# A change to a kernel

A Trainium2 kernel in raw Bass. Each change is traced through the code before it is run; then its result is given, and at the end why.

## The inputs

From the reference program:

~~~python
kernel_name = 'mk_gnn_ffn_d2_gnn_r8_c04f3a'
~~~

The reference program's inputs, by name, type and shape:

~~~text
x: float32 [1250, 768]
src: int32 [20000]
dst: int32 [20000]
L0_gnn_W0: float32 [768, 768]
L0_gnn_al0: float32 [12, 64]
L0_gnn_ar0: float32 [12, 64]
L0_gnn_b0: float32 [768]
L0_gnn_W1: float32 [768, 768]
L0_gnn_al1: float32 [12, 64]
L0_gnn_ar1: float32 [12, 64]
L0_gnn_b1: float32 [768]
L0_gnn_W2: float32 [768, 768]
L0_gnn_al2: float32 [1, 768]
L0_gnn_ar2: float32 [1, 768]
L0_gnn_b2: float32 [768]
L0_ffn_router_w: float32 [8, 768]
L0_ffn_w1: float32 [8, 256, 768]
L0_ffn_w2: float32 [8, 768, 256]
L1_gnn_W1: float32 [768, 2048]
L1_gnn_a1_src: float32 [4, 512]
L1_gnn_a1_dst: float32 [4, 512]
L1_gnn_b1: float32 [2048]
L1_gnn_W2: float32 [2048, 768]
L1_gnn_a2_src: float32 [1, 768]
L1_gnn_a2_dst: float32 [1, 768]
L1_gnn_b2: float32 [768]
L1_ffn_Wg: float32 [768, 8]
L1_ffn_W1: float32 [8, 768, 384]
L1_ffn_b1: float32 [8, 384]
L1_ffn_W2: float32 [8, 384, 768]
L1_ffn_b2: float32 [8, 768]
~~~

## The kernel

This version passes the check below. Parts that the changes do not touch are left out, as marked.

~~~python
from contextlib import ExitStack
import numpy as np
import concourse.bass as bass
from concourse import mybir
F32 = mybir.dt.float32
BF16 = mybir.dt.bfloat16
I16 = mybir.dt.int16
I32 = mybir.dt.int32
ALU = mybir.AluOpType
ACT = mybir.ActivationFunctionType
AX = mybir.AxisListType
N = 1250
P = 125
T = N // P
HALF = N // 2
HT = T // 2
E = 20000
EP = 125
PER = 4
GROUPS = E // (PER * EP)
C = 768
CK = C // 128
# ... lines 23 to 31 left out
SLOPE = 0.2
ST = 128
# ... lines 34 to 46 left out
STREAM, STREAM_TO = 3, 7
BEHIND = 4
KEEP_AT, BACK_AT, FINISH_AT_BLOCK, REUSE_AT = 4, 7, 6, 11
TURN_BANK, BACK_BANK = 7, 6
# ... lines 51 to 70 left out
class Step:
    def __init__(self, eng, sem):
        self.eng, self.sem, self.base, self.k = eng, sem, 0, 0
    def add(self, instruction):
        instruction.then_inc(self.sem, 1)
        self.k += 1
    def wait(self):
        self.eng.wait_ge(self.sem, self.base + self.k)
    def enter(self, i, per_round):
        self.kept = self.base + self.k
        self.base, self.k, self.per = self.kept + i * per_round, 0, per_round
    def leave(self, rounds):
        assert self.k == self.per, (self.k, self.per)
        self.base, self.k = self.kept + rounds * self.per, 0
class Gat:
    def __init__(self, name, heads, width, k_tiles, prep, spill, add_z, signals, before):
        self.inner = before if before is not None and before.batched else None
        self.name, self.H, self.D, self.KT = name, heads, width, k_tiles
        self.F = heads * width
        self.K = k_tiles * 128
# ... lines 91 to 106 stand in the diff
        laid = heads - own
        of_rest = [n - (u == 0) for u, n in enumerate(of)]
        of_dma = of_rest if own else of
        told = 0 if heads == 1 else 1
        self.totals = dict(
            w_in=[48, 64] if spill else [16] * 2, v_in=self.vectors, scored=T, x_in=[16 * HT * (not spill and self.inner is None)] * 2, x_free=T, half_prep=T, mid=T, prepped=T, tp_ready=G * T, xt_ready=G * T,
            zp_ready=NC * T, z_ready=NC * T, ones=1, spilled=[16 * HT * spill] * 2, elt_ready=3 * told, elt_sb=3 * told, scaled=1, el_out=16 * told,
            elb_in=[16 * n for n in of_rest], r_ready=heads, rt_ready=laid, rt_sb=laid, r_out=[16 * n for n in of_dma],
# ... lines 115 to 120 stand in the diff
        self.since = {k: [0, 0] if isinstance(v, list) else 0 for k, v in self.totals.items()}
        if before is not None:
# ... lines 123 to 130 left out
        self.w_in = signals["w_in"]
        self.v_in = signals["v_in"]
        self.scored = signals["scored"]
        self.scaled = signals["scaled"]
        self.relued = signals["relued"]
# ... lines 136 to 141 stand in the diff
        self.r2_in = signals["r2_in"]
        self.x_in = signals["x_in"]
# ... lines 144 to 147 left out
        self.tp_ready = signals["tp_ready"]
# ... lines 149 to 151 left out
        self.ones = signals["ones"]
# ... lines 153 to 170 left out
class Moe:
    def __init__(self, name, inner, balanced, bias, sem, yg_in, yg_free, before):
        self.name, self.I, self.IC, self.balanced, self.bias = name, inner, inner // 128, balanced, bias
# ... lines 174 to 179 left out
        self.tp_ready = s("tp_ready")
# ... lines 181 to 197 left out
        self.w_in = s("w_in", 2)
# ... lines 199 to 204 left out
        self.loads = 48 if bias else 32
        self.yg_in, self.yg_free, self.before = yg_in, yg_free, before
        self.y_done = s("y_done")
        self.stored = s("stored")
def graph_transformer(nc, A, out):
    ctx = ExitStack()
    with ctx:
        sems = []
        def sem(name):
            s = ctx.enter_context(nc.semaphore(name))
            sems.append(s)
            return s
        def sb(name, shape, dt=F32):
# ... lines 218 to 222 left out
        elr = sb("elr", [P, T * 24])
# ... lines 224 to 230 left out
        def carve(at, parts, width):
            assert at + width <= ARENA, (at, width)
            return arena[0:parts, at:at + width]
        P_AT, P_W = 0, 12500
        Z_AT, Z_W = P_AT + P_W, 10260
# ... lines 236 to 246 left out
        banks = [psum[:, i * 512:(i + 1) * 512] for i in range(8)]
        def dram(name, shape, dt=F32):
# ... lines 249 to 258 left out
        signals = dict(
            w_in=[sem("w_in0"), sem("w_in1")],
            v_in=sem("v_in"),
# ... lines 262 to 267 left out
            scored=sem("scored"),
            relued=sem("relued"),
# ... lines 270 to 275 stand in the diff
            r2_in=[sem("r2_in0"), sem("r2_in1")],
            x_in=[sem("x_in0"), sem("x_in1")],
# ... lines 278 to 281 left out
            tp_ready=sem("tp_ready"),
# ... lines 283 to 285 left out
            ones=sem("ones"),
# ... lines 287 to 305 left out
        layers = []
# ... lines 307 to 316 left out
        for n, L in enumerate(layers):
            L.W, L.al, L.ar = [(A["L0_gnn_W0"], A["L0_gnn_al0"], A["L0_gnn_ar0"]),
                               (A["L0_gnn_W1"], A["L0_gnn_al1"], A["L0_gnn_ar1"]),
                               (A["L0_gnn_W2"], A["L0_gnn_al2"], A["L0_gnn_ar2"]),
                               (A["L1_gnn_W1"], A["L1_gnn_a1_src"], A["L1_gnn_a1_dst"]),
                               (A["L1_gnn_W2"], A["L1_gnn_a2_src"], A["L1_gnn_a2_dst"])][n]
# ... lines 323 to 329 stand in the diff
                at = YG_AT + YG * C
            else:
# ... lines 332 to 350 left out
            if L.batched:
# ... lines 352 to 357 left out
                at += 4 * HALF
                L.rb2 = [carve(at + u * N, P, N) for u in range(2)]
# ... lines 360 to 366 stand in the diff
                L.row = [L.rb[0][:, r, :] for r in range(2)]
                L.e = [carve(at + u * HALF, P, HALF) for u in range(2)]
                at += 2 * HALF
                L.m = [carve(at + u * HALF, P, HALF) for u in range(2)]
                at += 2 * HALF
            if L.H > 1:
                L.junk = carve(at, P, HALF).bitcast(BF16)
                at += HALF
                width = HT * 64 if L.batched else L.D
# ... lines 376 to 491 left out
        tab = carve(at + 120, 1, 4 * T).bitcast(I32)
# ... lines 493 to 510 left out
        MAX_STEPS = [0, 1, 3, 4, 6, 7, 9, 10, 12, 13]
        ROWS_AT = 15
# ... lines 513 to 518 stand in the diff
            e.nop(nofuse=True)
        def graph_sync(e):
            e.dma_start(ident[:, :], A["ident"]).then_inc(gs["in"], 16)
            e.dma_start(iota, over(A["nodes"])).then_inc(gs["in"], 16)
            e.dma_start(lim, A["group_limits"]).then_inc(gs["in"], 16)
            e.dma_start(spread[:, :], A["spread"]).then_inc(gs["in"], 16)
            for j, name in enumerate(("dst", "src")):
# ... lines 526 to 536 stand in the diff
        def load_residual(e, L, M):
            e.wait_ge(L.r_ready, L.since["r_ready"] + 1)
            e.dma_start(M.wr, M.router.rearrange("(k p) e -> p k e", p=128)).then_inc(M.c_in, 16)
            e.dma_start(M.rbias, over(M.raw_bias)).then_inc(M.c_in, 16)
            e.dma_start(M.lanes, over(A["lanes"])).then_inc(M.c_in, 16)
            e.dma_start(M.order, over(A["order"])).then_inc(M.c_in, 16)
            e.dma_start(M.steps, over(A["steps"])).then_inc(M.c_in, 16)
            e.dma_start(M.node, A["node_ids"]).then_inc(M.c_in, 16)
            e.dma_start(M.lower, A["before"]).then_inc(M.c_in, 16)
            if M.bias:
                e.dma_start(M.b1, A["L1_b1"]).then_inc(M.c_in, 16)
            with e.Fori(0, HT) as i:
                for u in range(2):
# ... lines 550 to 555 stand in the diff
                    e.wait_ge(L.tp_ready, L.since["tp_ready"] + len(L.groups) * (t - 1))
                e.dma_start(L.xin[t % 2], by_tile(L.src)[:, t, :]).then_inc(L.x_in[t % 2], 16)
# ... lines 558 to 563 stand in the diff
                with e.Fori(1 if L.late else 0, HT) as i:
                    for u in range(2):
                        t = 2 * i + u
                        e.wait_ge(L.x_free, L.since["x_free"] + t + 1)
                        e.dma_start(L.xin[u], by_tile(L.src)[:, t, :]).then_inc(L.x_in[u], 16)
# ... lines 569 to 606 left out
            def load_z(h, u):
                e.dma_start(L.zh[u][:, :, 0:L.D], by_tile(z_heads[h, :, :])).then_inc(L.z_in[u], 16)
# ... lines 609 to 625 left out
            if L.spill:
                for u in range(2):
                    e.wait_ge(L.spilled[u], L.since["spilled"][u] + 16 * HT)
                e.wait_ge(L.ones, L.since["ones"] + 1)
# ... lines 630 to 649 left out
        def moe_sync(e, M, following):
# ... lines 651 to 656 left out
            def load_piece(k, lo, hi):
                rows = slice(k * 128, (k + 1) * 128)
                e.dma_start(following.w_sb[:, k, lo:hi], following.W[rows, lo:hi]).then_inc(following.w_in[k // 3], 16)
# ... lines 660 to 714 left out
        def begin_late(e, L, following):
# ... lines 716 to 718 left out
            for u in range(2):
                e.wait_ge(L.stored[u], L.since["stored"][u] + 16 * (HT * (L.H - 2) + 1))
                e.dma_start(following.xin[u][:, 0:done], by_tile(following.src)[:, u, 0:done]).then_inc(following.x_in[u], 16)
            e.wait_ge(L.p_ready, L.since["p_ready"] + 4 + 2 * T * L.H)
            e.dma_start(following.xbias, over(following.src_bias)).then_inc(following.v_in, 16)
        def gat_to_gat(e, L, following):
# ... lines 725 to 734 left out
            if following.inner is None:
                previous_stored(e, L)
            gat_sync(e, following)
# ... lines 738 to 746 stand in the diff
            p_is_free(e, layers[2])
            moe_sync(e, moes[0], layers[3])
            gat_sync(e, layers[3])
# ... lines 750 to 752 left out
        def gat_gpsimd(e, L):
            def store(h):
                for half in range(2):
                    for d in range(HT):
# ... lines 757 to 760 left out
                        e.dma_start(by_tile(L.dst)[:, j, bass.ds(h * L.D, L.D)],
                                    L.og[j % 2][:, 0:L.D]).then_inc(L.stored[j % 2], 16)
# ... lines 763 to 766 left out
        def moe_gpsimd(e, M):
            e.wait_ge(y_clear, 16 * (MAX_TILES - MIN_TILES))
            e.wait_ge(M.c_in, 128 if M.bias else 112)
# ... lines 770 to 773 left out
            e.tensor_copy(M.rows, M.list[:, 0:1]).then_inc(M.rows_ready, 1)
# ... lines 775 to 777 left out
            with e.Fori(0, n) as g:
                e.wait_ge(M.xg_in, 16 * g + 16)
                apart(e)
                e.tensor_copy(M.rows, M.list[:, bass.ds(g + 1, 1)]).then_inc(M.rows_ready, 1)
# ... lines 782 to 801 left out
        def _(e):
            e.sem_inc(gs["oh"], PER * GROUPS)
            e.sem_inc(gs["used"], PER * GROUPS + PER)
            L = layers[0]
            e.sem_inc(L.x_free, 2)
            e.sem_inc(L.p_free, 2)
            e.sem_inc(L.p_ready, 4)
            e.sem_inc(L.scored, 2)
            e.sem_inc(L.out_done, 2)
            with e.Fori(MIN_TILES, MAX_TILES) as g:
                e.dma_start(y_rows.rearrange("(g p) f -> p g f", p=ST)[:, g, :], A["no_outputs"]).then_inc(y_clear, 16)
            for M in moes:
                e.sem_inc(M.xt_ready, 3)
                for u in range(2):
                    e.sem_inc(M.xn_out[u], 16)
                e.sem_inc(M.y_sb, 1)
                e.sem_inc(M.h_sb, 1)
                e.sem_inc(M.y_out, 16)
# ... lines 820 to 825 left out
        def graph_begin(e):
# ... lines 827 to 834 left out
            e.transpose(banks[7][0:2 * T, 0:GROUPS], rng, ident[0:GROUPS, 0:GROUPS]).then_inc(gs["ranges_t"], 1)
            e.wait_ge(gs["ranges"], 2)
# ... lines 837 to 848 stand in the diff
                e.wait_ge(gs["blk_sb"], b)
            for c, (_, w) in enumerate(cuts):
# ... lines 851 to 879 left out
        def gat_tensor(e, L):
            G, NC = len(L.groups), len(L.chunks)
            def transposes(t, u):
                e.wait_ge(L.prepped, L.since["prepped"] + t + 1)
                for g, (k0, n) in enumerate(L.groups):
# ... lines 885 to 888 left out
                    ins.then_inc(L.tp_ready, 1)
            def project(t, u, chunks=range(NC)):
                e.wait_ge(L.xt_ready, L.since["xt_ready"] + 2 + G * (t + 1))
                for c in chunks:
                    at, w = L.chunks[c]
                    bank = banks[2 + (u * NC + c) % L.ring]
                    e.wait_ge(L.z_ready, L.since["z_ready"] + RING - L.ring + NC * t + c + 1)
                    for k in range(L.KT):
                        ins = e.matmul(bank[0:P, 0:w], L.xt[u][:, k, :], L.w_sb[:, k, at:at + w],
                                       start=(k == 0), stop=(k == L.KT - 1))
                        if c == 0 and k == 0:
                            ins.then_inc(L.x_free, 1)
# ... lines 901 to 910 stand in the diff
                        graph_block(e, b, *told)
                    if b >= 1:
                        e.wait_ge(gs["at_sb"], 3 * b)
                        transposes(b - 1, (b - 1) % 2)
# ... lines 915 to 920 stand in the diff
                        graph_turn(e, b, 0)
                    if b + 1 < T:
                        told = graph_span(e, b + 1)
# ... lines 924 to 935 left out
            def project_first():
# ... lines 937 to 939 left out
                for part in range(2):
                    if part == 1:
                        e.wait_ge(L.w_in[1], L.since["w_in"][1] + 16)
# ... lines 943 to 950 left out
            def both(t, u, last):
                if not (last and u == 1):
                    transposes(t + 1, 1 - u)
                if L.late and isinstance(t, int) and t == 0:
                    project_first()
                else:
                    project(t, u)
            def spread_el(tiles):
                for t in tiles:
                    e.wait_ge(L.scored, L.since["scored"] + 2 + t + 1)
                    ins = e.matmul(banks[5 + t // 4][0:P, (t % 4) * P:(t % 4 + 1) * P], L.elr[:, t, 0:1].to_broadcast([P, P]),
                                   ident[0:P, 0:P], start=True, stop=True)
                ins.then_inc(L.el_spread, 1)
# ... lines 964 to 977 left out
            if L.late:
                for u in range(2):
                    both(u, u, False)
# ... lines 981 to 991 stand in the diff
                both(T - 1, 1, True)
                spread_el(range(8, T))
            for g in range(3 if L.H > 1 else 0):
                if g == 0:
                    e.wait_ge(L.scored, L.since["scored"] + 2 + T)
# ... lines 997 to 1002 left out
            def turn_r(h, u):
# ... lines 1004 to 1007 left out
                bank = banks[3 if isinstance(h, int) and h == 0 else TURN_BANK if L.batched else 0]
                e.transpose(bank[0:2 * T, 0:P], small[0:P, 64 + u * 2 * T:64 + (u + 1) * 2 * T], ident[0:P, 0:P]).then_inc(L.rt_ready, 1)
# ... lines 1010 to 1077 left out
            def batched_head(h, u, first, last):
                for j in range(2 * T):
# ... lines 1080 to 1097 left out
                        turn_r(h + 1, 1 - u)
                    if j >= BEHIND:
# ... lines 1100 to 1105 stand in the diff
            spread_r(1)
            if L.batched:
# ... lines 1108 to 1128 left out
        def turn_nodes(e, M, t):
            if t == 0:
                e.wait_ge(M.c_in, 128 if M.bias else 112)
            e.wait_ge(M.prepped, t + 1)
            for g in range(2):
# ... lines 1134 to 1137 left out
                ins.then_inc(M.tp_ready, 1)
            if t > 0:
                route_nodes(e, M, t - 1)
        def moe_tensor(e, M):
# ... lines 1142 to 1161 left out
            def expert(x, u, i):
                e.wait_ge(M.w_in[u], M.loads * (i + 1))
# ... lines 1164 to 1186 left out
        def _(e):
# ... lines 1188 to 1190 left out
            for n in range(3, 5):
                gat_tensor(e, layers[n])
            moe_tensor(e, moes[1])
# ... lines 1194 to 1199 stand in the diff
                e.wait_ge(gs["bias"], b - 1)
            for c, (at, w) in enumerate(cuts):
                ins = e.activation(a_blk[b % 2][:, at:at + w], banks[4 + c][0:P, 0:w], ACT.Copy)
            ins.then_inc(gs["blk_sb"], 1)
        def keep_turned(e, b, g):
            e.wait_ge(gs["at_ready"], 3 * b + g + 1)
            n = min(4, T - 4 * g)
            e.activation(AT[:, 4 * g:4 * g + n, b * P:(b + 1) * P],
                         banks[TURN_BANKS[g]][0:P, 0:n * P].rearrange("p (s d) -> p s d", s=n),
                         ACT.Copy).then_inc(gs["at_sb"], 1)
        def gat_scalar(e, L):
            G, NC = len(L.groups), len(L.chunks)
            if L is layers[0]:
                e.sem_inc(L.xt_ready, 2)
                e.sem_inc(L.z_ready, RING)
                e.sem_inc(L.e_ready, 2)
            def mid(t, u):
                e.wait_ge(L.half_prep, L.since["half_prep"] + t + 1)
                if L.prep == "ln":
# ... lines 1219 to 1221 left out
            def turned(t, u):
                for g, (k0, n) in enumerate(L.groups):
                    e.wait_ge(L.tp_ready, L.since["tp_ready"] + G * t + g + 1)
                    e.activation(L.xt[u][:, k0:k0 + n, :], banks[g % 2][:, 0:n * P].rearrange("p (k n) -> p k n", k=n),
                                 ACT.Copy).then_inc(L.xt_ready, 1)
# ... lines 1227 to 1232 stand in the diff
                        e.wait_ge(L.scored, L.since["scored"] + t + 1)
                    if L.spill and c == 1 and isinstance(i, int) and i == 0:
# ... lines 1235 to 1240 left out
                    if L.batched:
                        o = L.z[:, t, at // 64:(at + w) // 64, 0:64]
                        s = bank[0:P, 0:w].rearrange("p (h f) -> p h f", f=64)
                    elif L.spill:
# ... lines 1245 to 1250 stand in the diff
                    e.wait_ge(L.z_ready, L.since["z_ready"] + RING + NC * (t + 1))
                    e.dma_start(z_heads[1:L.H, :, :].rearrange("h (t p) f -> p t h f", p=P)[:, t, :, :],
# ... lines 1253 to 1258 stand in the diff
                        mid(b, b % 2)
                    if b >= 1:
# ... lines 1261 to 1266 left out
                        keep(b - 2, b % 2, None, [1])
                    if b < T:
# ... lines 1269 to 1274 stand in the diff
                turned(0, 0)
            def around(i):
# ... lines 1277 to 1293 left out
            for g in range(3 if L.H > 1 else 0):
                n = min(4, T - 4 * g)
# ... lines 1296 to 1301 stand in the diff
                for u in range(2):
                    e.wait_ge(L.spilled[u], L.since["spilled"][u] + 16 * HT)
            def copy_row1(half):
# ... lines 1305 to 1307 left out
                e.activation(L.row[0][:, at + 4 * P:at + HALF], banks[4 + 2 * half][0:P, 0:P], ACT.Copy).then_inc(L.row1_sb, 1)
# ... lines 1309 to 1316 left out
            def rows(h, u):
                e.wait_ge(L.rt_ready, L.since["rt_ready"] + h + L.batched)
                bank = banks[3 if isinstance(h, int) and h == 0 else TURN_BANK if L.batched else 0]
                e.activation(L.rt[u], bank[0:2 * T, 0:P], ACT.Copy).then_inc(L.rt_sb, 1)
            def exps(h, u, i, js):
                for j in js:
# ... lines 1323 to 1326 left out
                    e.activation(L.e[j % 2], L.m[j % 2], ACT.Exp, bias=L.el2[:, s, bass.ds(h, 1)]).then_inc(L.e_ready, 1)
            def relu(h, u, i, j):
# ... lines 1329 to 1334 left out
                e.activation(L.r2[half][0:P, s % 3, :], L.erb[u][:, half * HALF:(half + 1) * HALF], ACT.Relu,
                             bias=L.el8[:, s, bass.ds(h, 1)], scale=1.0 - SLOPE).then_inc(L.relued, 1)
            def exponentials(h, j):
                half, s = j // T, j % T
                if vector_block(h, j):
                    e.wait_ge(L.added, L.since["added"] + heads_before(h, ADDS, ADDS + MORE) + moved_before(h) + of_vector(h, j) + 1)
                    src = L.ex[j % 4]
                else:
                    e.wait_ge(L.t_ready, L.since["t_ready"] + heads_before(h, TURNS, TURNS - MORE) - moved_before(h) + j - of_vector(h, j) + 1)
                    src = block_exponents(j)
                e.wait_ge(L.p_ready, L.since["p_ready"] + 2 * T * h + j + 1)
                apart(e)
                e.activation(L.ex[j % 4], src, ACT.Exp, bias=L.el2[:, s, bass.ds(h, 1)]).then_inc(L.e_ready, 1)
# ... lines 1348 to 1393 left out
        def moe_scalar(e, M):
# ... lines 1395 to 1419 left out
            def expert(x):
                lo, hi = span(e, M, x)
                with e.Fori(lo, hi) as g:
# ... lines 1423 to 1428 left out
                    for ci in range(M.IC):
                        src = banks[6][:, ci * ST:(ci + 1) * ST]
# ... lines 1431 to 1450 left out
        def graph_begin_vector(e, st):
# ... lines 1452 to 1486 left out
            e.tensor_copy(tab, tab_f).then_inc(gs["ranges"], 1)
# ... lines 1488 to 1499 left out
        def graph_bias(e, b):
            e.wait_ge(gs["blk_sb"], b + 1)
            e.tensor_scalar(MB[:, b, :], a_blk[b % 2], 0.0, NONE, ALU.is_equal, ALU.mult).then_inc(gs["bias"], 1)
        def add_loops(e):
            for t in range(T):
                e.tensor_tensor(AT[:, t, t * P:(t + 1) * P], AT[:, t, t * P:(t + 1) * P], ident[0:P, 0:P], ALU.add)
                e.tensor_tensor(MB[:, t, t * P:(t + 1) * P], MB[:, t, t * P:(t + 1) * P], noti[:, :], ALU.mult).then_inc(gs["loops"], 1)
# ... lines 1507 to 1516 left out
        def norm_b(e, st, o, x, u, root, root_at, done):
# ... lines 1518 to 1521 left out
            e.tensor_scalar(o, x, small[0:P, 24 + 2 * u:25 + 2 * u], inv, ALU.subtract, ALU.mult).then_inc(done, 1)
# ... lines 1523 to 1532 left out
        def gat_vector(e, st, L):
            if L is layers[0]:
                graph_begin_vector(e, st)
            elif not L.late:
                e.wait_ge(L.v_in, L.since["v_in"] + L.vectors)
            if L.batched or L.inner is None and not L.spill:
                e.memset(L.z_ones, 1.0).then_inc(L.ones, 1)
            def prep(t, u, i):
                if L.spill:
                    x = moes[0].acc[:, t, :]
                    add_outputs(e, moes[0], t)
                    e.wait_ge(moes[0].y_done, t + 1)
                    norm_a(e, st, x, u, L.half_prep)
                    e.wait_ge(L.x_free, L.since["x_free"] + t + 1)
                    norm_b(e, st, L.xin[u], x, u, L.mid, L.since["mid"] + t + 1, L.prepped)
                    return
                x = L.xin[u]
                if L.inner is not None:
                    e.wait_ge(L.x_free, L.since["x_free"] + t + 1)
                    by_head = lambda a: a.rearrange("p (h d) -> p h d", d=64)
                    st.add(e.tensor_tensor(by_head(x), L.inner.z[:, t, :, 0:64], by_head(L.xbias), ALU.add))
                    st.wait()
                    e.tensor_scalar(L.low[u], x, 0.0, None, ALU.min).then_inc(L.half_prep, 1)
                    e.wait_ge(L.mid, L.since["mid"] + t + 1)
                    e.scalar_tensor_tensor(out=x, in0=L.low[u], scalar=-1.0, in1=x, op0=ALU.add, op1=ALU.max).then_inc(L.prepped, 1)
                    return
                if L.prep == "ln":
                    e.wait_ge(L.x_in[u], L.since["x_in"][u] + 16 * (i + 1))
                    norm_a(e, st, x, u, L.half_prep)
                    norm_b(e, st, x, x, u, L.mid, L.since["mid"] + t + 1, L.prepped)
# ... lines 1563 to 1615 stand in the diff
                prep(1, 1, 0)
# ... lines 1617 to 1630 stand in the diff
            v = [small[0:P, 44:44 + T], small[0:P, 54:54 + T]]
            part = [small[0:P, 128:128 + T], small[0:P, 138:138 + T], mx]
            max_junk = L.junk if L.batched else L.sjunk
            def max_part(g, tiles):
                e.wait_ge(L.el_spread, L.since["el_spread"] + g + 1)
                n = min(4, T - 4 * g) * P
                for t in tiles:
                    st.wait()
# ... lines 1639 to 1650 stand in the diff
            def max_tile(h, u, i, t):
# ... lines 1652 to 1656 left out
            def max_end(h, u):
# ... lines 1658 to 1667 left out
                e.scalar_tensor_tensor(out=r[:, T:2 * T], in0=er, scalar=SLOPE, in1=v[1], op0=ALU.mult, op1=ALU.subtract).then_inc(L.r_ready, 1)
# ... lines 1669 to 1686 left out
            def copy_row2(half):
# ... lines 1688 to 1692 left out
                e.tensor_copy(L.row[1][:, at + 4 * P:at + HALF], banks[5 + 2 * half][0:P, 0:P]).then_inc(L.row2_sb, 1)
# ... lines 1694 to 1704 left out
            def weights(h, j):
# ... lines 1706 to 1712 left out
                if L.batched:
                    e.scalar_tensor_tensor(out=Ph[half][:, s, :], in0=L.ex[j % 4], scalar=2.0, in1=counts,
                                           op0=ALU.min, op1=ALU.mult).then_inc(L.p_ready, 1)
                    return
                e.scalar_tensor_tensor(out=Ph[half][:, s, :], in0=L.e[j % 2], scalar=2.0,
                                       in1=counts, op0=ALU.min, op1=ALU.mult).then_inc(L.p_ready, 1)
            rds = [small[0:P, 110 + half * HT:110 + (half + 1) * HT] for half in range(2)]
            def finish(h, half, tiles=range(HT)):
                rd = rds[half if L.batched else 0]
                if L.batched:
# ... lines 1723 to 1729 left out
                    e.tensor_tensor(o, sums[:, :, 0:64], rd.rearrange("p (t o) -> p t o", o=1).to_broadcast([P, HT, 64]),
                                    ALU.mult).then_inc(L.out_done, 1)
# ... lines 1732 to 1734 left out
                    for part in range(2):
                        zh = L.z[:, part * HT:(part + 1) * HT, h, 0:64]
                        st.add(e.tensor_tensor(zh, L.og[part][:, 0:HT * 64].rearrange("p (t f) -> p t f", t=HT), zh, ALU.add))
                    return
                for d in tiles:
                    j = half * HT + d
                    e.wait_ge(L.ag_ready, L.since["ag_ready"] + T * h + j + 1)
                    bank = 2 + 2 * (j if isinstance(h, int) and h == 0 and j < STREAM else j % 2)
# ... lines 1743 to 1748 left out
                    late = L.spill and isinstance(h, int) and h == L.H - 1
# ... lines 1750 to 1752 left out
                    for c, (at, w) in enumerate(L.cols):
                        w -= c
                        src = banks[bank + c][0:P, 0:w]
# ... lines 1756 to 1890 left out
            following = layers[4]
# ... lines 1892 to 1909 left out
        def moe_vector(e, st, M):
# ... lines 1911 to 1979 left out
            if M.balanced:
# ... lines 1981 to 1989 left out
                e.tensor_tensor(g[6], g[0], wide(col[1]), ALU.mult).then_inc(M.gates, 1)
            else:
                e.tensor_tensor(g[6], g[7], g[1], ALU.mult).then_inc(M.gates, 1)
# ... lines 1993 to 2006 left out
            def copy_outputs(g, u):
# ... lines 2008 to 2010 left out
                for c in range(2):
                    o, src = M.y[:, c * (C // 2):(c + 1) * (C // 2)], banks[2 + c][:, 0:C // 2]
# ... lines 2013 to 2042 left out
def kernel(**inputs):
    import concourse.bacc as bacc
    from concourse.bass_utils import run_bass_kernel_spmd as run
    a = {n: np.ascontiguousarray(inputs[n]) for n in _KEEP}
    a["L0_router"] = np.ascontiguousarray(np.asarray(inputs["L0_ffn_router_w"]).T)
# ... lines 2048 to 2053 stand in the diff
    a["order"] = np.arange(EX, 0, -1).astype(np.float32)
    a["lanes"] = np.arange(ST).astype(np.float32)
    a["no_outputs"] = np.zeros((ST, C), np.float32)
# ... lines 2057 to 2066 left out
~~~

## The check

Each version is built for the chip and then run in the instruction-level simulator with its race detector on. The run must end, and the outputs must be finite and agree with the reference within bounds. A version can fail by a data race, a semaphore race, a deadlock, NaN or inf, wrong values, a read of memory that it has not written, or a refusal by the build. The simulator fills memory that was never written with NaN and refuses most reads of bytes that still belong to an earlier tile.

## Change 1, to the kernel above

~~~diff
--- before.py
+++ after.py
@@ -91,16 +91,18 @@
         self.prep, self.spill, self.add_z = prep, spill, add_z
         self.batched = width == 64
         self.late = k_tiles == 16
+        self.told = not spill and not self.late
+        self.extra = 2 * heads if self.told else 0
         self.groups = [(g, min(4, k_tiles - g)) for g in range(0, k_tiles, 4)]
         if spill:
             self.chunks = [(h * width, width) for h in range(heads)]
             self.ring = 2
         else:
-            self.chunks = [(0, self.F // 2), (self.F // 2, self.F // 2)]
+            self.chunks = [(0, self.F // 2), (self.F // 2, self.F // 2 + self.extra)]
             self.ring = 2
         self.cols = [(0, width + 1)] if self.batched else [(0, width // 2), (width // 2, width // 2 + 1)]
         bias = prep == "elu"
-        self.vectors = 48 if bias else 32
+        self.vectors = 16 * bias + 32 * (not self.told)
         G, NC, of = len(self.groups), len(self.chunks), [(heads + 1) // 2, heads // 2]
         banks = 2 * heads if self.batched else T * heads
         own = not self.batched
@@ -115,6 +117,7 @@
             el_spread=3, r_first=1, r_spread=2, row1_sb=2, row2_sb=2,
             rb_in=[16 * n * own for n in of_dma], relued=(2 * T * heads - len(FIRST_LEAN)) * self.batched, t_ready=(TURNS * heads - MORE - moved_before(heads)) * self.batched,
             added=(ADDS * heads + MORE + moved_before(heads)) * self.batched, rb2_in=[16 * n * self.batched for n in of_rest],
+            wt_in=32 * self.told, wa_ready=self.told, wa_kept=self.told, wa_in=self.told,
             sums_sb=2 * heads * self.batched, back=2 * heads * self.batched,
             er_in=[16 * n * self.batched for n in of], r2_in=[48 * heads * self.batched] * 2, z_in=[16 * n * spill for n in of_dma], e_ready=2 * T * heads, leaned=2 * T * heads * (not self.batched),
             p_ready=2 * T * heads, p_free=2 * heads * (not self.batched), ag_ready=banks, out_done=banks, stored=[(8 * banks - 16) * (heads > 1 and not self.batched)] * 2)
@@ -136,6 +139,10 @@
         self.t_ready = signals["t_ready"]
         self.added = signals["added"]
         self.sums_sb = signals["sums_sb"]
+        self.wt_in = signals["wt_in"]
+        self.wa_ready = signals["wa_ready"]
+        self.wa_kept = signals["wa_kept"]
+        self.wa_in = signals["wa_in"]
         self.back = signals["back"]
         self.rb2_in = signals["rb2_in"]
         self.er_in = signals["er_in"]
@@ -270,6 +277,10 @@
             t_ready=sem("t_ready"),
             added=sem("added"),
             sums_sb=sem("sums_sb"),
+            wt_in=sem("wt_in"),
+            wa_ready=sem("wa_ready"),
+            wa_kept=sem("wa_kept"),
+            wa_in=sem("wa_in"),
             back=sem("back"),
             rb2_in=[sem("rb2_in0"), sem("rb2_in1")],
             er_in=[sem("er_in0"), sem("er_in1")],
@@ -323,7 +334,12 @@
             L.src = [A["x"], None, None, None, raw3][n]
             L.src_bias = [None, A["L0_gnn_b0"], A["L0_gnn_b1"], None, A["L1_gnn_b1"]][n]
             L.dst = raw3
-            L.w_sb = carve(P_AT, 128, L.KT * L.F).rearrange("p (k f) -> p k f", k=L.KT)
+            L.w_sb = carve(P_AT, 128, L.KT * (L.F + L.extra)).rearrange("p (k f) -> p k f", k=L.KT)
+            if L.told:
+                L.wt = carve(P_AT + CK * (C + 24), 128, CK * C).rearrange("p (f k) -> p f k", f=CK)
+                L.spots = carve(Z_AT + 9060, 128, CK * L.extra).rearrange("p (f e) -> p f e", f=CK)
+                L.wa = carve(Z_AT + 9210, 128, CK * L.extra).rearrange("p (k e) -> p k e", k=CK)
+                L.turned_w, L.turned_a = A["L0_wt" + L.name[1]], A["L0_spots" + L.name[1]]
             at = S_AT
             if L.spill:
                 L.xin = [carve(XN_AT + u * L.K, P, L.K) for u in range(2)]
@@ -360,7 +376,7 @@
                 at += 2 * N
                 L.row = [carve(Z_AT + T * 12 * 65, P, N), L.rb2[0]]
                 L.sums = carve(Z_AT + T * 12 * 65, 65, HALF)
-                L.last_sums = [carve(P_AT + CK * C + half * HALF, 65, HALF) for half in range(2)]
+                L.last_sums = [carve(P_AT + CK * (C + 24) + half * HALF, 65, HALF) for half in range(2)]
             else:
                 L.rb = [carve(at + u * 2 * N, P, 2 * N).rearrange("p (r d) -> p r d", r=2) for u in range(min(2, L.H))]
                 at += 2 * N * min(2, L.H)
@@ -513,6 +529,7 @@
         TURN_BANKS = (7, 0, 1)
         TURN_EARLY, ROWS_EARLY = 7, 8
         TURN_FIRST, ROWS_FIRST = 13, 14
+        EARLY_MAXES = [0, 2, 4, 7, T]
         FIRST_MAXES = [0, 0] + [1] * 16 + [2, 2]
         NODES_AT = {3: [0], 4: [1], 5: [2, 3], 6: [4, 5], 7: [6], 8: [7], 9: [8]}
         def apart(e):
@@ -526,11 +543,11 @@
                 e.dma_start(e_nat[j], A[name].rearrange("(j e) -> j e", j=GROUPS)).then_inc(gs["in"], 16)
         def load_projection(e, L, part):
             rows = slice(part * L.KT // 2, (part + 1) * L.KT // 2)
-            e.dma_start(L.w_sb[:, rows, :], L.W.rearrange("(k p) f -> p k f", p=128)[:, rows, :]).then_inc(L.w_in[part], 16)
+            e.dma_start(L.w_sb[:, rows, 0:L.F], L.W.rearrange("(k p) f -> p k f", p=128)[:, rows, :]).then_inc(L.w_in[part], 16)
         def load_vectors(e, L):
             if L.late:
                 e.wait_ge(L.v_in, L.since["v_in"] + 16)
-            for u, r in enumerate((L.al, L.ar)):
+            for u, r in enumerate(() if L.told else (L.al, L.ar)):
                 e.dma_start(L.al_b[u].rearrange("p h d -> p (h d)"), over(r.rearrange("h d -> (h d)"))).then_inc(L.v_in, 16)
             if L.src_bias is not None and not L.late:
                 e.dma_start(L.xbias, over(L.src_bias)).then_inc(L.v_in, 16)
@@ -550,6 +567,9 @@
                     t = 2 * i + u
                     e.wait_ge(L.out_done, L.since["out_done"] + t + 1)
                     e.dma_start(M.rawt[u], by_tile(M.res)[:, t, :]).then_inc(M.x_in[u], 16)
+        def load_turned(e, L):
+            e.dma_start(L.spots, L.turned_a.rearrange("(f p) e -> p f e", p=128)).then_inc(L.wt_in, 16)
+            e.dma_start(L.wt, L.turned_w.rearrange("(f p) k -> p f k", p=128)).then_inc(L.wt_in, 16)
         def load_first_tiles(e, L, tiles):
             for t in tiles:
                 if t >= 2:
@@ -558,6 +578,9 @@
         def gat_sync(e, L):
             if not L.spill:
                 load_vectors(e, L)
+            if L is layers[1]:
+                e.wait_ge(L.tp_ready, L.since["tp_ready"] + len(L.groups))
+                load_turned(e, layers[2])
             if L is layers[0]:
                 load_first_tiles(e, L, range(2, T))
             elif not L.spill and L.inner is None:
@@ -738,9 +761,12 @@
         @block.sync
         def _(e):
             graph_sync(e)
+            load_turned(e, layers[0])
             load_first_tiles(e, layers[0], range(2))
             for part in range(2):
                 load_projection(e, layers[0], part)
+            e.wait_ge(layers[0].wa_ready, 1)
+            load_turned(e, layers[1])
             gat_sync(e, layers[0])
             gat_to_gat(e, layers[0], layers[1])
             gat_to_gat(e, layers[1], layers[2])
@@ -837,12 +863,17 @@
             e.transpose(banks[6][0:1, 0:2 * T], red, ident[0:2 * T, 0:2 * T]).then_inc(gs["ranges_t"], 1)
             e.wait_ge(gs["ranges"], 3)
             e.wait_ge(gs["zero"], 1)
+        def weigh(e, L, bank):
+            e.wait_ge(L.wt_in, L.since["wt_in"] + 32)
+            for k in range(CK):
+                for f in range(CK):
+                    ins = e.matmul(bank[:, k * L.extra:(k + 1) * L.extra], L.wt[:, f, k * 128:(k + 1) * 128], L.spots[:, f, :],
+                                   start=(f == 0), stop=(f == CK - 1))
+            ins.then_inc(L.wa_ready, 1)
         def graph_span(e, b):
-            return [load() for load in graph_bounds(e, b)]
-        def graph_bounds(e, b):
-            return (lambda: e.value_load(tab[0:1, b:b + 1], min_val=0, max_val=GROUPS - 1),
-                    lambda: e.value_load(tab[0:1, T + b:T + b + 1], min_val=1, max_val=GROUPS),
-                    lambda: e.value_load(tab[0:1, 2 * T + b:2 * T + b + 1], min_val=0, max_val=T * GROUPS))
+            return (e.value_load(tab[0:1, b:b + 1], min_val=0, max_val=GROUPS - 1),
+                    e.value_load(tab[0:1, T + b:T + b + 1], min_val=1, max_val=GROUPS),
+                    e.value_load(tab[0:1, 2 * T + b:2 * T + b + 1], min_val=0, max_val=T * GROUPS))
         def graph_block(e, b, lo, hi, before):
             acc = [banks[4 + c][0:P, 0:w] for c, (_, w) in enumerate(cuts)]
             if b >= 1:
@@ -901,10 +932,13 @@
                     ins.then_inc(L.zp_ready, 1)
             if L is not layers[0]:
                 transposes(0, 0)
+            if L.told and L is not layers[0]:
+                e.wait_ge(L.wa_in, L.since["wa_in"] + 1)
             for c in range(0 if L is layers[0] else 1 if L.late else 2):
                 e.wait_ge(L.w_in[c], L.since["w_in"][c] + L.totals["w_in"][c])
             def project_with_graph():
                 graph_begin(e)
+                weigh(e, L, banks[3])
                 told = graph_span(e, 0)
                 for b in range(T + 1):
                     if b < T:
@@ -915,6 +949,7 @@
                     if b == 2:
                         for c in range(2):
                             e.wait_ge(L.w_in[c], L.since["w_in"][c] + L.totals["w_in"][c])
+                        e.wait_ge(L.wa_in, 1)
                     if b >= 2:
                         project(b - 2, b % 2, [0])
                     if b < T:
@@ -981,11 +1016,13 @@
             if L is layers[0]:
                 project_with_graph()
             else:
-                with e.Fori(1 if L.late else 0, HT - 2) as i:
+                with e.Fori(1 if L.late else 0, HT - 3) as i:
                     for u in range(2):
                         both(2 * i + u, u, False)
+                both(T - 6, 0, False)
+                spread_el(range(0, 4))
+                both(T - 5, 1, False)
                 both(T - 4, 0, False)
-                spread_el(range(0, 4))
                 both(T - 3, 1, False)
                 both(T - 2, 0, True)
                 spread_el(range(4, 8))
@@ -1100,6 +1137,10 @@
                         sum_block(h, (j - BEHIND) // T, (j - BEHIND) % T)
                     elif not first:
                         sum_block(h - 1, 1, T + j - BEHIND)
+            following = layers[layers.index(L) + 1] if L.batched else None
+            if following is not None:
+                weigh(e, following, banks[4])
+                e.wait_ge(following.wa_kept, following.since["wa_kept"] + 1)
             spread_r(0)
             if L.batched:
                 turn_r(0, 0)
@@ -1194,6 +1235,10 @@
         def graph_begin_scalar(e):
             e.wait_ge(gs["et_ready"], 1)
             e.activation(e_t.rearrange("p w a j -> p (w a j)"), banks[7][0:EP, 0:2 * PER * GROUPS], ACT.Copy).then_inc(gs["et_sb"], 1)
+        def keep_weighed(e, L, bank, o):
+            e.wait_ge(L.wa_ready, L.since["wa_ready"] + 1)
+            src = bank[:, 0:CK * L.extra].rearrange("p (k e) -> p k e", k=CK)
+            return e.activation(o, src, ACT.Copy)
         def keep_block(e, b):
             e.wait_ge(gs["blk_ready"], b + 1)
             if b >= 2:
@@ -1227,6 +1272,7 @@
             def keep(t, u, i, chunks=range(NC)):
                 for c in chunks:
                     at, w = L.chunks[c]
+                    w -= L.extra * (c == 1)
                     bank = banks[2 + (u * NC + c) % L.ring]
                     e.wait_ge(L.zp_ready, L.since["zp_ready"] + NC * t + c + 1)
                     if L.spill and c == 1:
@@ -1245,6 +1291,8 @@
                         o, s = L.stage[u][:, c - 1, :] if c else L.zh[0][:, t, 0:w], bank[0:P, 0:w]
                     else:
                         o, s = L.z[:, t, at:at + w], bank[0:P, 0:w]
+                    if L.told and c == 1:
+                        e.activation(L.elr[:, t, :], bank[0:P, w:w + L.extra], ACT.Copy).then_inc(L.scored, 1)
                     ins = e.activation(o, s, ACT.Copy)
                     ins.then_inc(L.z_ready, 1)
                 if L.spill:
@@ -1253,6 +1301,7 @@
                                 L.stage[u]).then_inc(L.spilled[u], 16)
             def keep_with_graph():
                 graph_begin_scalar(e)
+                keep_weighed(e, L, banks[3], L.w_sb[:, :, L.F:L.F + L.extra]).then_inc(L.wa_in, 1)
                 for b in range(T + 1):
                     if b < T:
                         keep_block(e, b)
@@ -1269,6 +1318,9 @@
                         keep_turned(e, b, 1)
                         keep_turned(e, b, 2)
                 keep(T - 1, 1, None)
+            if L.told and L is not layers[0]:
+                e.wait_ge(L.wa_kept, L.since["wa_kept"] + 1)
+                e.activation(L.w_sb[:, :, L.F:L.F + L.extra], L.wa, ACT.Copy).then_inc(L.wa_in, 1)
             if L is not layers[0]:
                 mid(0, 0)
                 mid(1, 1)
@@ -1296,6 +1348,8 @@
                 e.wait_ge(L.elt_ready, L.since["elt_ready"] + g + 1)
                 e.activation(L.elt[0:2 * L.H, 4 * g * P:(4 * g + n) * P], banks[g % 2][0:2 * L.H, 0:n * P], ACT.Copy).then_inc(L.elt_sb, 1)
             if L.batched:
+                following = layers[layers.index(L) + 1]
+                keep_weighed(e, following, banks[4], following.wa).then_inc(following.wa_kept, 1)
                 e.wait_ge(L.el_out, L.since["el_out"] + 16)
             e.wait_ge(L.scaled, L.since["scaled"] + 1)
             if L.spill:
@@ -1563,53 +1617,35 @@
                     return
                 low_half(e, st, L, t, u, i)
                 elu_half(e, L, t, u)
-            def score(t, u, behind=None):
+            def score(t, u):
+                if L.told:
+                    return
                 if L.late and t == 0:
                     e.wait_ge(L.v_in, L.since["v_in"] + L.vectors)
                 e.wait_ge(L.z_ready, L.since["z_ready"] + RING + len(L.chunks) * (t + 1))
-                if not L.batched:
-                    for h in range(L.H):
-                        zt = L.z[:, t, 0:C] if not L.spill else L.stage[u][:, h - 1, :] if h else L.zh[0][:, t, 0:L.D]
-                        for r in range(2):
-                            st.wait()
-                            apart(e)
-                            ins = e.tensor_tensor_reduce(L.sjunk[:, 0:L.D], zt, L.al_b[r][:, h, :], 1.0, 0.0, ALU.mult, ALU.add,
-                                                         L.elr[:, t, r * L.H + h:r * L.H + h + 1])
-                            if h < L.H - 1 or r == 0:
-                                st.add(ins)
-                    ins.then_inc(L.scored, 1)
-                    e.wait_ge(L.scored, L.since["scored"] + 2 + t + 1)
-                    return
-                zt = L.z[:, t, :, 0:64]
-                for r in range(2):
-                    st.wait()
-                    st.add(e.tensor_tensor(L.prod, zt, L.al_b[r], ALU.mult))
-                    if behind is not None:
-                        behind(r)
-                    st.wait()
-                    ins = e.tensor_reduce(L.elr[:, t, r * L.H:(r + 1) * L.H], L.prod, AX.X, ALU.add)
-                    if r == 0:
-                        st.add(ins)
+                for h in range(L.H):
+                    zt = L.z[:, t, 0:C] if not L.spill else L.stage[u][:, h - 1, :] if h else L.zh[0][:, t, 0:L.D]
+                    for r in range(2):
+                        st.wait()
+                        apart(e)
+                        ins = e.tensor_tensor_reduce(L.sjunk[:, 0:L.D], zt, L.al_b[r][:, h, :], 1.0, 0.0, ALU.mult, ALU.add,
+                                                     L.elr[:, t, r * L.H + h:r * L.H + h + 1])
+                        if h < L.H - 1 or r == 0:
+                            st.add(ins)
                 ins.then_inc(L.scored, 1)
                 e.wait_ge(L.scored, L.since["scored"] + 2 + t + 1)
             if L.inner is not None:
                 st.wait()
             def prepare_with_graph():
-                told = [load() for load in graph_bounds(e, 0)]
+                told = graph_span(e, 0)
                 for b in range(T):
                     u, x = b % 2, L.xin[b % 2]
                     one_hots(e, b, *told)
                     e.wait_ge(L.x_in[u], L.since["x_in"][u] + 16 * (b // 2 + 1))
                     norm_a(e, st, x, u, L.half_prep)
-                    told, loads = [], graph_bounds(e, b + 1) if b + 1 < T else []
-                    if b == 3:
-                        e.wait_ge(L.v_in, L.since["v_in"] + L.vectors)
-                    if b >= 3:
-                        score(b - 3, (b - 3) % 2, lambda r, told=told, loads=loads: told.append(loads[r]()) if loads else None)
+                    told = graph_span(e, b + 1) if b + 1 < T else None
                     norm_b(e, st, x, x, u, L.mid, L.since["mid"] + b + 1, L.prepped)
-                    told += [load() for load in loads[len(told):]]
                     graph_bias(e, b)
-                score(T - 3, 1)
                 e.wait_ge(gs["bias"], T)
             if not L.late and L is not layers[0]:
                 prep(0, 0, 0)
@@ -1617,14 +1653,14 @@
             if L is layers[0]:
                 prepare_with_graph()
             elif L.batched:
-                with e.Fori(0, HT - 1) as i:
-                    st.enter(i, 6 + (8 if L.prep == "ln" else 2))
+                with e.Fori(0, HT - 3) as i:
+                    st.enter(i, 2)
                     for u in range(2):
                         prep(2 * i + 2 + u, u, i + 1)
                         score(2 * i + u, u)
-                    st.leave(HT - 1)
+                    st.leave(HT - 3)
             else:
-                for t in range(T - 2):
+                for t in range(T - 6):
                     prep(t + 2, t % 2, t // 2 + 1)
                     score(t, t % 2)
             mx = small[0:P, 32:32 + T]
@@ -1639,12 +1675,19 @@
                     apart(e)
                     st.add(e.tensor_tensor_reduce(max_junk[:, 0:n], banks[5 + g][0:P, 0:n], MB[:, t, 4 * g * P:4 * g * P + n], 1.0, -3.0e38,
                                                   ALU.add, ALU.max, part[g][:, t:t + 1]))
-            if not L.batched and L.inner is not None:
-                e.memset(L.z_ones, 1.0).then_inc(L.ones, 1)
-            max_part(0, range(T))
+            if L is layers[0]:
+                max_part(0, range(T))
+            for t in range(T - 2 if L is layers[0] else T - 6, T - 2):
+                prep(t + 2, t % 2, t // 2 + 1)
+                if t == T - 3 and not L.batched and L.inner is not None:
+                    e.memset(L.z_ones, 1.0).then_inc(L.ones, 1)
+                score(t, t % 2)
+                max_part(0, range(EARLY_MAXES[t - T + 6], EARLY_MAXES[t - T + 7]))
             score(T - 2, 0)
-            max_part(1, range(T))
+            max_part(1, range(0, HT + 1))
             score(T - 1, 1)
+            max_part(1, range(HT + 1, T))
+            e.wait_ge(L.scored, L.since["scored"] + 2 + T)
             st.add(e.tensor_scalar(L.el2, L.elr[:, :, 0:L.H], SLOPE, None, ALU.mult))
             e.tensor_scalar(L.el8, L.elr[:, :, 0:L.H], 1.0 - SLOPE, None, ALU.mult).then_inc(L.scaled, 1)
             e.wait_ge(L.scaled, L.since["scaled"] + 1)
@@ -2048,6 +2091,14 @@
     a["L0_w1"] = np.ascontiguousarray(np.asarray(inputs["L0_ffn_w1"]).transpose(0, 2, 1))
     a["L0_w2"] = np.ascontiguousarray(np.asarray(inputs["L0_ffn_w2"]).transpose(0, 2, 1))
     a["L1_b1"] = np.ascontiguousarray(np.asarray(inputs["L1_ffn_b1"]).reshape(EX, -1, 128).transpose(2, 0, 1))
+    for n in range(3):
+        a[f"L0_wt{n}"] = np.ascontiguousarray(a[f"L0_gnn_W{n}"].T)
+        heads, width = a[f"L0_gnn_al{n}"].shape
+        spots = np.zeros((heads, width, 2, heads), np.float32)
+        for r, name in enumerate(("al", "ar")):
+            for h in range(heads):
+                spots[h, :, r, h] = a[f"L0_gnn_{name}{n}"][h]
+        a[f"L0_spots{n}"] = np.ascontiguousarray(spots.reshape(heads * width, 2 * heads))
     a["ident"] = np.eye(128, dtype=np.float32)
     a["spread"] = np.concatenate([np.eye(P), np.ones((1, P))]).astype(np.float32)
     a["nodes"] = np.arange(N, dtype=np.int16)
~~~

### Trace

1. Diff in order.
- `Gat`: `told`, `extra = 2*heads`, chunk 1 widened, `vectors` reduced, four semaphore totals added.
- Carves: `w_sb` widened; `wt`, `spots`, `wa` new; `last_sums` moved.
- Sync: projection DMA limited to `0:L.F`, al/ar loads dropped for told layers, `load_turned` issued at three places.
- Tensor: `weigh` into bank 3 or 4, `wa_in` and `wa_kept` waits, `spread_el(range(0, 4))` moved earlier. `graph_bounds` becomes a tuple of loads.
- Scalar: `keep_weighed`, a copy of `wa` into `w_sb`, and `elr` written in `keep` with `scored`.
- Vector: `score` returns for told layers, loops are cut by two pairs, max parts are interleaved.
- Host: transposed weights and `spots` are built.

2. Shapes. A batched layer with 12 heads has F=768 and `extra`=24. Chunk 1 is (384, 408), below 512 fp32, so it fits one bank. A told layer with one head has `extra`=2 and chunk 1 of 386. `weigh` writes 6*24=144 columns on 128 partitions, also one bank. Its six groups run one after another in disjoint columns; a later start clears only bits of finished sums, which the Trainium skill's PSUM page says leaves the data intact.

3. Arena. `w_sb` takes 6*792=4752 words from `P_AT`; `wt` takes 4752..9360, inside 12500. `spots` takes Z 9060..9204 and `wa` 9210..9354, inside 10260. The batched z takes 7800 and `row[0]` ends at 9050, so neither touches them. `last_sums` takes P 4752..6002, past the widened `w_sb`. The graph temporaries are in omitted lines, so their overlap with the first `wt` cannot be judged here.

4. Does any loader overwrite a live `wt`? The layer 1 load waits `wa_ready >= 1`, attached to the last layer 0 `weigh` matmul. The layer 2 load waits for layer 1's first `len(groups)` = 2 `tp_ready` increments. Those Tensor instructions follow layer 0's `weigh` of layer 1's weights and layer 0's own reads of P and `last_sums`; matmuls complete in order by the skill's TensorE page. The two DMAs of one load add 32, and waits are for 32, 64 and 96, each a full count with no later load in flight.

5. Does the layer 0 start block? Sync issues graph inputs, `wt`, the first two x tiles and the projection before it waits for `wa_ready`. Tensor's `graph_begin` waits on `ranges` and `zero`, produced from the graph inputs. Scalar finishes `graph_begin_scalar` before waiting on `wa_ready`. No shown edge requires x tile 2 there.

6. First use of the extra columns. In layer 0 Scalar copies bank 3 into `w_sb[:, :, 768:792]` and increments `wa_in`; Tensor waits `wa_in >= 1` before `project(0)`. That also orders the bank 3 read before chunk 1 is written there. The DMA writes only columns 0..767, so writers are disjoint and each word of 384..791 is written before reading.

7. Bank 4 in `weigh(e, following, banks[4])`: it follows the projection and the elt turns. `el_spread` uses banks 5, 6 and 7, elt uses 0 and 1. The next shown bank 4 use is `copy_row1`'s row spread, and Tensor first waits `wa_kept`, set by Scalar's read. Scalar reaches that read after the three elt copies, whose transposes Tensor issued before. There is no cycle.

8. Is P free when Scalar copies `wa` into the next `w_sb`? Scalar waits only on its own `wa_kept`, which orders the read of `wa`. The write lands on old `Ph[0]` space, read by Tensor's last head. The deciding wait would be in the omitted end of `gat_scalar`. `last_sums` lies in that same Ph region, so its writer must already be behind the half 0 sums; whether that writer is Scalar is not printed. No fault follows from the printed lines, but this stays the weakest place.

9. `scored` counts. The preset gives 2, and Scalar adds one per tile at c==1, so T=10 per told layer. Vector returns early and adds none. Tile 3 needs since+6, matched after four keeps; the last needs since+12. The elr read and z copy share a bank; `z_ready` is on the later ScalarE instruction, whose queue is strict FIFO, so bank release covers both. Vector waits `since+2+T` before reading all of `elr` for `el2`.

10. Does z lose its ordering, since `scored` fires before the z copy? The exponentials are later Scalar instructions; their `e_ready` feeds Vector's `p_ready`, which gates Tensor's sums. The last z copy is therefore behind that chain.

11. Vector loop: HT-3=2 trips give prep 2..5. The batched layer with `inner` adds one `st` per prep, two per trip, matching `st.enter(i, 2)`. Then t=4..7 prep 6..9, so all ten tiles are prepared. `EARLY_MAXES` gives 0-2, 2-4, 4-7, 7-10: ten tiles for part 0. Part 1 runs 0-6 and 6-10.

12. Can `max_part(0)` at t=4 deadlock? It waits for `spread_el(0..4)`, issued after `both(4)`. That needs prepped 6, true after prep(5), and xt from Scalar. Non-told layers have scored tiles 0..3 already. For part 1, Tensor needs prepped 10 for `both(8)`; Vector gave it at t=7. For non-told layers tile 8's projection comes before the spread, so `score(8)` finishes first. The late layer runs tiles 0, 1, then i=1, then 4..9: complete.

13. `v_in`: a told layer with bias expects 16 and gets one `xbias` DMA; layer 0 expects 0 and issues none. The late layer stays at 48. The host's `spots` rows are (head, width), columns r*heads+h, matching `elr`'s el-then-er order, and `wt` is W transposed, so `weigh` forms W·a with k on the output partitions. Values agree up to fp32 rounding.

14. Weighing: no printed line yields a definite failure. The riskiest access is Scalar's write of the extra columns into P space at a layer start (step 8), followed by the first `wt` load beside graph buffers. The riskiest access with a printed close is bank 4, ended by `e.wait_ge(following.wa_kept, ...)`. The forecast is a pass, with a data race as the residual danger.

Verdict before the run: it passes the check (chance of passing: 71 in 100).

### Result

The version failed with a semaphore race.

~~~text
SemaphoreRace: Activation (I-10275) increments semaphore 109:scored from 10 to 11 and is not ordered after PE (I-2910)'s wait for it >= 9, which can be met by Pool (I-1358) (incremented it to 2) and also by this update: on hardware the wait may pass after either.
~~~

## Trying a fix

The message sets Pool's `e.sem_inc(L.scored, 2)` against Activation's increments. PE's wait for 9 is layer 0's tile 6 (2+6+1), meant to count Pool's 2 and seven keeps. Activation's ninth increment, 10 to 11, could meet it without Pool's 2. Moving `.then_inc(L.scored, 1)` into `keep` lost the order that Vector's own counted waits gave. Scalar must wait for the preset first; keeping it on Pool leaves the other orders intact. A second slip in the totals: `wa_kept=self.told` counts one for layer 0, which raises `wa_in` but not `wa_kept`. With `since` summing earlier totals, as `wa_in` needs, Tensor in layer 0 waits for `wa_kept` 2 while Scalar raises it to 1: a deadlock. Layer 0's total must be 0.

~~~diff
--- before.py
+++ after.py
@@ -118,5 +118,5 @@
             rb_in=[16 * n * own for n in of_dma], relued=(2 * T * heads - len(FIRST_LEAN)) * self.batched, t_ready=(TURNS * heads - MORE - moved_before(heads)) * self.batched,
             added=(ADDS * heads + MORE + moved_before(heads)) * self.batched, rb2_in=[16 * n * self.batched for n in of_rest],
-            wt_in=32 * self.told, wa_ready=self.told, wa_kept=self.told, wa_in=self.told,
+            wt_in=32 * self.told, wa_ready=self.told, wa_kept=int(self.told and before is not None), wa_in=self.told,
             sums_sb=2 * heads * self.batched, back=2 * heads * self.batched,
             er_in=[16 * n * self.batched for n in of], r2_in=[48 * heads * self.batched] * 2, z_in=[16 * n * spill for n in of_dma], e_ready=2 * T * heads, leaned=2 * T * heads * (not self.batched),
@@ -1259,4 +1259,5 @@
                 e.sem_inc(L.z_ready, RING)
                 e.sem_inc(L.e_ready, 2)
+                e.wait_ge(L.scored, 2)
             def mid(t, u):
                 e.wait_ge(L.half_prep, L.since["half_prep"] + t + 1)
~~~

Pool alone can meet Scalar's wait for 2, and Scalar's increments follow it, so the increment to 11 comes after everything PE's wait for 9 counted. Pool presets `scored` before any wait printed there, so no cycle arises. `wa_kept` is then awaited at 1 for layer 1 and 2 for layer 2, as raised. The sum in `since` rests on left-out lines. What remains is a data race hidden until now, at the reused P space or in `elr`; a pass is more likely than not. Chance of passing: 70 in 100.

The patched version passed the check.

The run confirms the two edits together; neither was run alone, so the `wa_kept` deadlock is unproven and rests on left-out lines that set `since`. For the check the patch cures the fault: `e.wait_ge(L.scored, 2)` puts every Activation increment of `scored` behind Pool's preset. It gives up only Scalar's freedom to run past that point before the preset, and no part of the change. The data race that the try still feared was not reported. The patched version was not run on a chip.

## Why change 1 failed

For a wait for at least a count, an increment that it did not count is safe when ordered after the wait, or after the increments that it counted. Tensor's wait was meant to count Pool's preset, and nothing shown ordered Activation behind that preset. Before the change Vector followed its own increment with `e.wait_ge(L.scored, L.since["scored"] + 2 + t + 1)`. At tile 0 that is 3, which needs the preset, so every later increment came after it.

The second slip, which no run showed alone, has a plain rule: a declared total must equal the increments made under that layer's name, leaving out a preset made once for all layers, since later layers' waits build on it.

By the code's arithmetic the first fault would not harm a chip. Pool adds at most 2, so Tensor's count cannot be met before seven tiles are scored, and a late preset only delays Tensor. Not run.

On a chip. Only the checker objects to this; by the code and the pages no harm to the result on a chip follows (not run).

The trace in hindsight. Step 9 fell short: "The preset gives 2, and Scalar adds one per tile" is a true count, but the step checked only totals. It never asked which engine issues the preset, or what the deleted Vector self-wait had ordered. Pool's block and the removed line are both printed.

Step 7 concludes "There is no cycle" without checking the number in the `wa_kept` wait. If `since` sums earlier totals, as its uses imply, that wait is for 2, and the second increment comes only from Scalar in layer 1, behind Scalar's own wait for 2 at that layer's start. Tensor and Scalar would then both wait for good, so the conclusion would be false; no run tested that alone. In the patched version layer 0 counts 0. Step 8 relied on Scalar's own wait on that semaphore, again without its number.

Step 14's "no printed line yields a definite failure" is false for the check: the preset, the new increments and the removed self-wait that make the race are all printed. Its residual danger was a data race, and the run reported a semaphore race.

To carry over. When a semaphore's increments move to another engine, check that each increment which a wait does not count is ordered after that wait or after the increments it counts, a preset included, and list what each deleted self-wait ordered. For every new semaphore, compare each layer's declared total with the increments actually made under that layer's name.
